# A change to a kernel

A Trainium2 kernel in raw Bass. Each change is traced through the code before it is run; then its result is given, and at the end why.

## The inputs

The reference program's inputs, by name, type and shape:

~~~text
L0_attn_a_x: float32 [4, 256, 256]
L0_attn_a_Wq: float32 [256, 256]
L0_attn_a_bq: float32 [256]
L0_attn_a_Wl: float32 [256, 128]
L0_attn_a_bl: float32 [128]
L0_attn_a_Wk: float32 [128, 256]
L0_attn_a_bk: float32 [256]
L0_attn_a_Wv: float32 [128, 256]
L0_attn_a_bv: float32 [256]
L0_attn_a_Wq2kv: float32 [16, 64]
L0_attn_a_Wkv2h: float32 [64, 16]
L0_attn_a_bkv2h: float32 [16]
L0_attn_a_Wo: float32 [256, 256]
L0_attn_a_bo: float32 [256]
L0_attn_b_wq: float32 [256, 256]
L0_attn_b_wk: float32 [256, 256]
L0_attn_b_wv: float32 [256, 256]
L0_attn_b_wo: float32 [256, 256]
L0_attn_b_inv_freq: float32 [8]
L0_ffn_Wg: float32 [8, 256]
L0_ffn_W1: float32 [896, 256]
L0_ffn_W2: float32 [256, 896]
L0_ffn_W3: float32 [896, 256]
L0_ffn_A1: float32 [8, 32, 256]
L0_ffn_B1: float32 [8, 896, 32]
L0_ffn_A2: float32 [8, 32, 896]
L0_ffn_B2: float32 [8, 256, 32]
L0_ffn_A3: float32 [8, 32, 256]
L0_ffn_B3: float32 [8, 896, 32]
L1_attn_a_Wq: float32 [192, 256]
L1_attn_a_Wk: float32 [192, 256]
L1_attn_a_Wv: float32 [384, 256]
L1_attn_a_Wb: float32 [6, 256]
L1_attn_a_Wa: float32 [6, 256]
L1_attn_a_A_log: float32 [6]
L1_attn_a_dt_bias: float32 [6]
L1_attn_a_conv_wq: float32 [192, 4]
L1_attn_a_conv_wk: float32 [192, 4]
L1_attn_a_conv_wv: float32 [384, 4]
L1_attn_a_Wg: float32 [384, 256]
L1_attn_a_norm_w: float32 [64]
L1_attn_a_Wo: float32 [256, 384]
L1_attn_b_Wqkv_w: float32 [288, 256]
L1_attn_b_Wqkv_b: float32 [288]
L1_attn_b_out_w: float32 [256, 256]
L1_attn_b_out_b: float32 [256]
L1_ffn_proj1: float32 [1024, 256]
L1_ffn_proj1_bias: float32 [1024]
L1_ffn_proj2: float32 [256, 1024]
L1_ffn_proj2_bias: float32 [256]
L1_ffn_gate_w: float32 [256, 8]
~~~

## The kernel

This version passes the check below. Parts that the changes do not touch are left out, as marked.

~~~python
from contextlib import ExitStack
import concourse.bass as bass
from concourse import mybir
F32 = mybir.dt.float32
BF16 = mybir.dt.bfloat16
U32 = mybir.dt.uint32
ALU = mybir.AluOpType
ACT = mybir.ActivationFunctionType
AX = mybir.AxisListType
P = 128
B, T, D = 4, 256, 256
S = 2
# ... lines 13 to 23 left out
F, E, R, TOPK = 896, 8, 32, 2
# ... lines 25 to 27 left out
GH, DK, DV, CONV = 6, 32, 64, 4
GQK = 2 * GH * DK
GV = GH * DV
GALL = GQK + GV
GT = GALL // P
# ... lines 33 to 46 left out
    def claim(self, key, fills=1):
        b = self.n % BANKS
        self.n += 1
        before = self.uses[b]
# ... lines 51 to 56 left out
    def filled(self, key, fill=1):
# ... lines 58 to 60 left out
def hybrid_kernel(nc, x_in, masks, packs, where, out):
    with ExitStack() as ctx:
# ... lines 63 to 66 left out
        GROUPS = [p.shape[1] for p in packs]
        pk = [sb(f"pack{g}", [P, n]) for g, n in enumerate(GROUPS)]
        def w(name, rows=P):
            g, off, n, _ = where[name]
            return pk[g][0:rows, off:off + n]
# ... lines 72 to 151 left out
        convT, tokm, gate, kb, bv, KTt, QTt, KbT, QgT, G1, EG, AT, PT = ([] for _ in range(13))
        sqs = []
        kd, kbg, qg, Ukn, U0, U1, S1, osq, on, onT = ([] for _ in range(10))
# ... lines 155 to 180 left out
        small = [sb(f"small{s}", [P, 16, NT, GH]) for s in range(S)]
# ... lines 182 to 190 left out
        rv = [sb(f"rv{s}", [P, NT, GH]) for s in range(S)]
# ... lines 192 to 196 left out
        loaded = [sem(f"loaded{g}") for g in range(len(packs))]
# ... lines 198 to 206 left out
        def tsem(name):
            turn_sems.append(sem(name))
            return turn_sems[-1]
# ... lines 210 to 213 left out
        act_step, dve_step, pool_step = tsem("act_step"), tsem("dve_step"), tsem("pool_step")
# ... lines 215 to 227 left out
        rot_ready = tsem("rot_ready")
        prod_ready = tsem("prod_ready")
        prod_used = tsem("prod_used")
# ... lines 231 to 236 stand in the diff
        gate_exp = tsem("gate_exp")
        g_ready = tsem("g_ready")
        g1_ready = tsem("g1_ready")
# ... lines 240 to 248 left out
        orms = tsem("orms")
        gn_ready = tsem("gn_ready")
        on_ready = tsem("on_ready")
# ... lines 252 to 255 left out
        def psum(key, *shape):
            v = bank[ring.bank(key)]
            n = 1
            for d in shape:
                n *= d
            v = v[:, 0:n]
            if len(shape) > 1:
                names = "abc"[:len(shape)]
                v = v.rearrange("p (" + " ".join(names) + ") -> p " + " ".join(names),
                                **{names[i]: shape[i] for i in range(len(shape))})
            return v
        def wait_full(eng, key, fill=1):
            eng.wait_ge(full[ring.bank(key)], ring.filled(key, fill))
        def wait_drained(eng, key):
            eng.wait_ge(drained[ring.bank(key)], ring.drained(key))
        def claim(pe, key, fills=1):
# ... lines 272 to 275 left out
        def drain_of(key):
            return drained[ring.bank(key)]
        def weights_out(eng, k, g, b):
# ... lines 279 to 287 left out
            ins.then_inc(drain_of(key), 1)
# ... lines 289 to 291 left out
        def bcast(ap, n):
            return ap.unsqueeze(ap.ndim if hasattr(ap, "ndim") else len(ap.shape)).broadcast_to(list(ap.shape) + [n])
# ... lines 294 to 301 left out
        def program(stage):
            both = range(S)
# ... lines 304 to 308 left out
            for name in ("kv", "kv_fold"):
                for s in both:
                    stage(name, 0, s)
            attention(stage, 0, 1, (("router", 0, 0), ("spread_t", 0, 0), ("spread", 0, 0)))
            experts(stage, 0, 0, {1: [("norm_t", 1, 1)], 3: [("router", 0, 1)], 5: [("spread_t", 0, 1)],
                                  6: [("spread", 0, 1)]})
            stage("x_first", 0, (1, 0))
            stage("lora", 0, 0)
            stage("norm_x", 2, 0)
            experts(stage, 0, 1, token_heads(0))
            stage("spread_t", 1, 0)
            stage("lora", 0, 1)
            stage("spread", 1, 0)
            stage("norm_x", 2, 1)
            stage("x_first", 1, (0, 0))
            experts(stage, 1, 0, token_heads(1))
            stage("spread_t", 1, 1)
            stage("lora", 1, 0)
# ... lines 327 to 351 stand in the diff
            stage("norm_t", 6, 0)
            stage("delta_s", 0, 1)
# ... lines 354 to 360 stand in the diff
                                        2: [("norm_t", 6, 1), ("qkv_b", 0, 1)]})
            stage("ffn_in", 1, 0)
            stage("norm_t", 7, 1)
# ... lines 364 to 366 left out
        def chain(stage, s, beside):
            for l in range(1, LEVELS):
                stage("delta_level", 0, (s, l))
                for b in beside.get(l, ()):
                    stage(*b)
# ... lines 372 to 384 stand in the diff
                if m < FT and (m or (k, s) == (0, 0)):
                    stage("x_first", k, (s, m))
                if m >= 2:
                    stage("x_second", k, (s, m - 2))
                for b in beside.get(m, ()):
                    stage(*b)
            for i in range(TOPK):
                for a in range(NT):
                    stage("down", k, (s, i, a))
                    for b in beside.get(f"down{i}{a}", ()):
                        stage(*b)
            stage("lora_t", k, s)
        def attention(stage, k, ln, then, beside={}):
            units = S * NU
            for b in range(SCB):
                stage("scores", k, (0, b))
            for b_ in beside.get(-1, ()):
                stage(*b_)
            for g in range(units + 1):
                for b in range(SCB):
                    if g + 1 < units:
                        stage("scores", k, (g + 1, b))
                    if g and b < 2:
                        stage("values", k, (g - 1, b))
                if g < units:
                    stage("weights", k, g)
                for b_ in beside.get(g, ()):
                    stage(*b_)
                if g == NU + 1:
                    stage("out_in", k, 0)
                if g == NU + 2:
                    stage("out_proj", k, 0)
                    stage("norm_x", ln, 0)
                if g == NU + 3:
                    stage("norm_t", ln, 0)
            for b in then[0:1]:
                stage(*b)
            stage("out_in", k, 1)
            for b in then[1:2]:
                stage(*b)
            stage("out_proj", k, 1)
            stage("norm_x", ln, 1)
            for b in then[2:]:
                stage(*b)
        def nothing(k, s):
            pass
# ... lines 431 to 438 stand in the diff
                      .then_inc(x_loaded[s], 16)
                for s in range(S):
                    sp.wait_ge(x_final, s + 1)
                    sp.dma_start(out[it * S + s].rearrange("(a p) d -> p a d", p=P), X[s][:, :, :])\
                      .then_inc(x_stored, 16)
                sp.wait_ge(x_stored, 16 * S)
                sp.wait_ge(arrived, it * 4 + 4)
                sp.sem_inc(settled, 1)
                sp.sem_clear(range(sem_lo, sem_hi))
                sp.sem_inc(turn, 1)
        def next_turn(eng, it):
            eng.sem_inc(arrived, 1)
            eng.wait_ge(turn, it + 1)
        @block.tensor
        def _(pe):
# ... lines 454 to 465 left out
            def norm_t(k, s):
# ... lines 467 to 502 left out
            def qkv_b(_, s):
                wait_drained(pe, ("xnT", 6, s))
                pe.wait_ge(loaded[4], 16)
# ... lines 506 to 564 left out
            def out_proj(k, s):
                name, bias = (("a_wo", "a_bo"), ("d_wo", "d_bo"))[k]
                if k == 0 and s == 0:
                    pe.wait_ge(loaded[1], 16)
# ... lines 569 to 576 left out
            def router(k, s):
                r = k * S + s
                ln = 1 if k == 0 else 3
                if r == 0:
                    pe.wait_ge(loaded[1], 16)
# ... lines 582 to 646 left out
            def lora(k, s):
# ... lines 648 to 655 left out
            def heads_in(_, s):
                wait_drained(pe, ("xnT", 2, s))
                if s == 0:
                    pe.wait_ge(loaded[2], 16)
# ... lines 660 to 669 left out
            def head_out_t(_, s):
                pe.wait_ge(bctx_ready, s + 1)
                transposes(("bctxT", s), lambda t, a: ctxn[s][:, a, t * P:(t + 1) * P], KD)
            def head_out(_, s):
# ... lines 674 to 680 left out
            def delta_gate(_, s):
                wait_drained(pe, ("xnT", 4, s))
                if s == 0:
                    pe.wait_ge(loaded[3], 16)
# ... lines 685 to 694 left out
            def delta_conv(_, si):
# ... lines 696 to 701 left out
                last.then_inc(full[ring.bank(("cv", s, i))], 1)
            def delta_tok(_, s):
                pe.wait_ge(convs_ready, GT // 2 * (s + 1))
# ... lines 705 to 711 left out
            def delta_decay(_, s):
                pe.wait_ge(g_ready, s + 1)
                o = claim(pe, ("gd", s))
                gl = small[s][:, 9]
                mm(o[:, 0:GH], w("tri_up"), gl[:, 1, :], True)
                mm(o[:, GH:2 * GH], w("low_strict"), gl[:, 0, :], True).then_inc(full[ring.bank(("gd", s))], 1)
                pe.wait_ge(g1_ready, s + 1)
                for q in range(GH // 2):
                    o = claim(pe, ("L", s, q))
                    for hh in range(2):
                        for a in range(NT):
                            c = (hh * NT + a) * P
                            mm(o[:, c:c + P], GEs[:, 2 * q + hh, a, :], w("tri_up"), hh + a == 0)
                    mm(o[:, :], identb[:, :], neg4b[:, :, :].rearrange("p a b -> p (a b)"), False)\
                        .then_inc(full[ring.bank(("L", s, q))], 1)
            def delta_rows(_, s):
# ... lines 728 to 736 left out
            def delta_mats(_, s):
# ... lines 738 to 757 left out
                pe.transpose(o[0:64, P:2 * P], qg[s][:, P:GH * DK], ident).then_inc(full[ring.bank(("Qg", s))], 1)
            def delta_start(_, s):
# ... lines 760 to 822 left out
            def delta_o(_, s):
# ... lines 824 to 840 left out
            def delta_out_t(_, s):
                pe.wait_ge(on_ready, s + 1)
# ... lines 843 to 853 left out
            def ffn_in(k, s):
                r = k * S + s
                if r == 0:
                    pe.wait_ge(loaded[5], 16)
# ... lines 858 to 869 left out
                                 + [(HT[s][:, m, a * P:(a + 1) * P], w2[:, m, :]) for m in range(HT1)])
                last.then_inc(full[ring.bank(("fy", r))], 1)
            table = dict(norm_x=nothing, norm_t=norm_t, latent=latent, kv=kv, kv_fold=kv_fold,
# ... lines 873 to 879 stand in the diff
            pe.wait_ge(loaded[0], 16)
            pe.wait_ge(const_ready, 4)
            with pe.Fori(0, B // S, 1) as it:
# ... lines 883 to 885 left out
        def _(act):
            count = [0]
            def step(ins):
                count[0] += 1
                ins.then_inc(act_step, 1)
                return count[0]
            def move(key, dst, src, func=ACT.Copy, **kw):
                act.activation(dst, src, func, **kw).then_inc(drain_of(key), 1)
            def norm_t(k, s):
# ... lines 895 to 901 left out
            def scores(k, gb):
# ... lines 903 to 915 left out
                ins.then_inc(drain_of(key), 1)
# ... lines 917 to 925 left out
            def router(k, s):
# ... lines 927 to 957 left out
            def heads_in(_, s):
# ... lines 959 to 961 left out
            def head_scores(_, sah):
                s, a, h = sah
                if h == 1:
                    act.wait_ge(b_in, s * NT + a + 1)
                    act.activation(pw[s][:, a], sc[s][:, a], ACT.Exp, scale=HD ** -0.5).then_inc(b_exp, 1)
            def head_out_t(_, s):
# ... lines 968 to 970 left out
            def delta_gate(_, s):
                act.wait_ge(gate_in, s + 1)
                act.activation(expo[s][:, :, :], expin[s][:, :, :], ACT.Exp).then_inc(gate_exp, 1)
                for a in range(NT):
                    key = ("gt", s, a)
                    wait_full(act, key)
# ... lines 977 to 982 stand in the diff
            def delta_tok(_, s):
                for a in range(NT):
                    for i, (lo, hi) in enumerate(((0, 4), (4, GT))):
                        key = ("tm", s, a, i)
                        wait_full(act, key)
                        move(key, tokm[s][:, a, lo * P:hi * P], psum(key, (hi - lo) * P))
            def delta_decay(_, s):
                key = ("gd", s)
                wait_full(act, key)
                move(key, gdec[s][:, :, :], psum(key, 2, GH), ACT.Exp)
                for q in range(GH // 2):
                    key = ("L", s, q)
                    wait_full(act, key)
                    move(key, GEs[:, 2 * q:2 * q + 2].rearrange("p h a i -> p (h a i)"), psum(key, BANK), ACT.Exp)
            def delta_rows(_, s):
# ... lines 998 to 1004 left out
            def delta_mats(_, s):
# ... lines 1006 to 1011 left out
            def delta_start(_, s):
# ... lines 1013 to 1040 left out
            def delta_o(_, s):
                wait_full(act, ("O", s, 0))
                act.activation(osq[s][:, 0, :], psum(("O", s, 0), GV), ACT.Square).then_inc(osq_ready, 1)
                for b in range(4):
# ... lines 1045 to 1047 left out
                    act.activation(osq[s][:, 1, :].rearrange("p (h d) -> p h d", d=DV)[:, b:b + 4 * n - 3:4, :],
                                   psum(key, n, DV), ACT.Square).then_inc(osq_ready, 1)
            def delta_out_t(_, s):
# ... lines 1051 to 1054 left out
            def ffn_in(k, s):
                r = k * S + s
                for i in range(HT1 // 2):
# ... lines 1058 to 1061 left out
                    n = step(act.activation(HT[s][:, 2 * i, :], o[:, 0, :], ACT.Gelu, bias=b1[:, 2 * i:2 * i + 1]))
                    act.wait_ge(act_step, n)
                    move(key, HT[s][:, 2 * i + 1, :], o[:, 1, :], ACT.Gelu, bias=b1[:, 2 * i + 1:2 * i + 2])
            table = dict(norm_x=nothing, norm_t=norm_t, latent=latent, kv=nothing, kv_fold=nothing,
# ... lines 1066 to 1081 stand in the diff
                program(lambda name, k, s: table[name](k, s))
                next_turn(act, it)
        @block.vector
        def _(dve):
            count = [0]
            def step(ins):
                count[0] += 1
                ins.then_inc(dve_step, 1)
            def settle():
                dve.wait_ge(dve_step, count[0])
            def link(ins):
                step(ins)
                settle()
            def residual(key, s, n=NT * D):
                wait_full(dve, key)
                xf = X[s][:, :, :].rearrange("p a d -> p (a d)")
                dve.tensor_tensor(xf, psum(key, n), xf, ALU.add).then_inc(drain_of(key), 1)
                wait_drained(dve, key)
            def norm_x(k, s):
# ... lines 1101 to 1116 left out
            def queries(k, s, name, scale):
# ... lines 1118 to 1125 left out
                ins.then_inc(drain_of(key), 1)
            def latent(_, s):
                queries(0, s, "a_bq", 64 ** -0.5)
            def kv(_, s):
                for name, dst, bias in (("kT", kT, w("a_bk")), ("vT", vT, w("a_bv"))):
# ... lines 1131 to 1137 left out
                    ins.then_inc(drain_of(key), 1)
            def kv_fold(_, s):
# ... lines 1140 to 1146 left out
                ins.then_inc(drain_of(key), 1)
                key = ("vp", 0, s)
                wait_full(dve, key)
                dve.tensor_copy(Vp[s][:, :, :, 0:HD], psum(key, NT, NB, HD)).then_inc(drain_of(key), 1)
            def qkv_b(_, s):
# ... lines 1152 to 1160 left out
                ins.then_inc(drain_of(key), 1)
# ... lines 1162 to 1168 left out
                ins.then_inc(drain_of(key), 1)
# ... lines 1170 to 1181 left out
            def values(k, gb):
# ... lines 1183 to 1191 left out
                dve.tensor_tensor(c[:, :, :, u, :], o[:, :, :, 0:HD], bcast(rsum[:, g % PR], HD), ALU.mult)\
                   .then_inc(drain_of(key), 1)
                if u == NU - 1:
                    for v in range(NU):
                        wait_drained(dve, ("pv", k, s * NU + v))
                    dve.sem_inc(ctx_ready, 1)
            def out_proj(k, s):
                residual(("y", k, s), s)
            def router(k, s):
# ... lines 1201 to 1203 left out
                dve.tensor_copy(lg[s][:, :, :], psum(key, NT, E)).then_inc(drain_of(key), 1)
# ... lines 1205 to 1214 left out
                iota = w("iota")
# ... lines 1216 to 1231 left out
            def spread(k, s):
# ... lines 1233 to 1235 left out
                for i in range(2):
# ... lines 1237 to 1242 left out
                    dve.sem_inc(drain_of(key), 1)
            def product(k, s, i, m):
# ... lines 1245 to 1248 left out
                dve.tensor_tensor(x2T[s][:, i, m, :], psum(key, 2, T)[:, 1, :], silu_x[s][:, n % SX, :], ALU.mult)\
                   .then_inc(x2_first if i == 0 else drain_of(key), 1)
# ... lines 1251 to 1254 left out
            def down(k, sia):
                s, i, a = sia
                r = k * S + s
                if True:
# ... lines 1259 to 1265 left out
                    dve.tensor_tensor(dst[s][:, a].rearrange("p (e r) -> p e r", e=E),
                                      o[:, 1, :].rearrange("p (e r) -> p e r", e=E),
                                      bcast(onehotw[s][:, a, i, :], R), ALU.mult).then_inc(drain_of(key), 1)
# ... lines 1269 to 1273 left out
            def lora(k, s):
                residual(("lora2", k * S + s), s)
            def heads_in(_, s):
                for a in range(NT):
# ... lines 1278 to 1280 left out
                    for i, tab in enumerate((cos_t, sin_t)):
                        for j in range(2):
                            t = rtmp[s][:, i, :, :].rearrange("p h (j d) -> p h j d", j=2)
                            ins = dve.tensor_tensor(t[:, :, j, :], o[:, :, :, j],
# ... lines 1285 to 1287 left out
                    ins.then_inc(drain_of(key), 1)
# ... lines 1289 to 1293 left out
                dve.sem_inc(rot_ready, 1)
# ... lines 1295 to 1310 left out
            def head_mix(_, sah):
# ... lines 1312 to 1325 left out
                ins = dve.tensor_tensor(c, c, bcast(bmax[s][:, a], HD), ALU.mult)
# ... lines 1327 to 1330 left out
            def head_out(_, s):
                residual(("by", s), s)
            def delta_gate(_, s):
# ... lines 1334 to 1336 left out
                sm = small[s]
                link(dve.tensor_scalar(expin[s][:, :, 0:GH], o[:, :, 0, :], -1.0, None, ALU.mult))
                dve.tensor_tensor(sm[:, 0], o[:, :, 1, :], w("c_dt").unsqueeze(1).broadcast_to([P, NT, GH]),
                                  ALU.add).then_inc(drain_of(key), 1)
                wait_drained(dve, key)
                dve.scalar_tensor_tensor(out=expin[s][:, :, GH:2 * GH], in0=sm[:, 0], scalar=-1.0, in1=sm[:, 0],
                                         op0=ALU.mult, op1=ALU.min).then_inc(gate_in, 1)
            def delta_conv(_, si):
                s, i = si
                cw = w("c_conv").rearrange("p (t j) -> p t j", t=GT)
# ... lines 1347 to 1366 stand in the diff
                eb, u = expo[s][:, :, 0:GH], expo[s][:, :, GH:2 * GH]
                link(dve.tensor_scalar(sm[:, 1], eb, 1.0, None, ALU.add))
                link(dve.reciprocal(sm[:, 2], sm[:, 1]))
                link(dve.tensor_scalar(sm[:, 3], u, 2.0, None, ALU.add))
                link(dve.reciprocal(sm[:, 4], sm[:, 3]))
                link(dve.tensor_tensor(sm[:, 3], u, sm[:, 4], ALU.mult))
                link(dve.tensor_tensor(sm[:, 4], sm[:, 3], sm[:, 3], ALU.mult))
                link(dve.tensor_scalar(sm[:, 5], sm[:, 4], 1.0 / (2 * SERIES - 1), None, ALU.mult))
                for n in range(SERIES - 2, 0, -1):
                    link(dve.scalar_tensor_tensor(out=sm[:, 5], in0=sm[:, 5], scalar=1.0 / (2 * n + 1),
                                                  in1=sm[:, 4], op0=ALU.add, op1=ALU.mult))
                link(dve.scalar_tensor_tensor(out=sm[:, 6], in0=sm[:, 5], scalar=1.0, in1=sm[:, 3],
                                              op0=ALU.add, op1=ALU.mult))
                link(dve.tensor_scalar(sm[:, 7], sm[:, 0], 0.0, None, ALU.max))
                link(dve.scalar_tensor_tensor(out=sm[:, 8], in0=sm[:, 6], scalar=2.0, in1=sm[:, 7],
                                              op0=ALU.mult, op1=ALU.add))
                link(dve.scalar_tensor_tensor(out=sm[:, 7], in0=sm[:, 8], scalar=-1.0,
                                              in1=expA[:, :].unsqueeze(1).broadcast_to([P, NT, GH]),
                                              op0=ALU.mult, op1=ALU.mult))
                dve.tensor_scalar(sm[:, 9], sm[:, 7], G_MIN, None, ALU.max).then_inc(g_ready, 1)
            def delta_tok(_, s):
                sm = small[s]
                for a in range(NT):
                    for i in range(2):
                        wait_drained(dve, ("tm", s, a, i))
                sq = sqs[s]
                link(dve.tensor_tensor(sq, tokm[s][:, :, 0:GQK], tokm[s][:, :, 0:GQK], ALU.mult))
# ... lines 1394 to 1399 stand in the diff
                for a in range(NT):
                    step(dve.tensor_tensor(tq[:, a], tq[:, a], bcast(fac[s][:, a, :], DK), ALU.mult))
                settle()
                for a in range(NT):
                    ins = dve.tensor_tensor(kb[s][:, a, :].rearrange("p (h d) -> p h d", d=DK), tq[:, a, GH:2 * GH],
                                            bcast(sm[:, 2, a, :], DK), ALU.mult)
                    if a < NT - 1:
# ... lines 1407 to 1415 stand in the diff
                link(dve.tensor_tensor(kbg[s].rearrange(hd, d=DK), kb[s][:, 1, :].rearrange(hd, d=DK),
                                       bcast(g0, DK), ALU.mult))
                dve.tensor_tensor(qg[s].rearrange(hd, d=DK), tq[:, 1, 0:GH], bcast(g0, DK), ALU.mult)\
                   .then_inc(kdec_ready, 1)
            def delta_mats(_, s):
# ... lines 1421 to 1424 left out
                def under_decays(name, dst):
                    for b in range(4):
# ... lines 1427 to 1430 left out
                        sl = slice(b, b + 4 * (n - 1) + 1, 4)
                        dve.tensor_tensor(dst[:, sl].rearrange("p h a i -> p h (a i)"), o,
                                          GEs[:, sl].rearrange("p h a i -> p h (a i)"), ALU.mult)\
                           .then_inc(drain_of(key), 1)
                under_decays("A", ATs[s])
                under_decays("PT", PT[s])
            def delta_start(_, s):
# ... lines 1438 to 1449 left out
            def delta_level(_, sl):
                s, l = sl
                for q in range(GH // 2):
# ... lines 1453 to 1456 left out
                    dve.tensor_tensor(Yms[:, 2 * q:2 * q + 2].rearrange("p h a i -> p (h a) i"),
                                      psum(key, 2 * NT, P),
                                      levb[:, l, :].unsqueeze(1).broadcast_to([P, 2 * NT, P]), ALU.mult)\
                       .then_inc(drain_of(key), 1)
                for q in range(GH // 2):
                    for name, dst in (("dT", Tms), ("dW", Wms)):
# ... lines 1463 to 1474 left out
                        dve.tensor_tensor(v, v, psum(key, BANK), ALU.subtract).then_inc(drain_of(key), 1)
            def delta_o(_, s):
                dve.wait_ge(osq_ready, 5 * (s + 1))
                link(dve.tensor_reduce(rv[s][:, :, :].rearrange("p a h -> p (a h)"),
# ... lines 1479 to 1484 stand in the diff
                                  bcast(rv[s][:, 0, :], DV), ALU.mult).then_inc(drain_of(key), 1)
                for b in range(4):
                    key = ("O1", s, b)
                    n = 2 if b < 2 else 1
                    dve.tensor_tensor(on[s][:, 1, :].rearrange("p (h d) -> p h d", d=DV)[:, b:b + 4 * n - 3:4, :],
                                      psum(key, n, DV), bcast(rv[s][:, 1, b:b + 4 * n - 3:4], DV), ALU.mult)\
                       .then_inc(drain_of(key), 1)
                wait_drained(dve, ("O", s, 0))
                for b in range(4):
                    wait_drained(dve, ("O1", s, b))
                dve.wait_ge(gn_ready, s + 1)
                dve.tensor_tensor(on[s][:, :, :], on[s][:, :, :], gate[s][:, :, :], ALU.mult).then_inc(on_ready, 1)
            def delta_out(_, s):
                residual(("cy", s), s)
            def ffn_out(k, s):
                key = ("fy", k * S + s)
                residual(key, s)
                if k == 1:
                    dve.sem_inc(x_final, 1)
            table = dict(norm_x=norm_x, norm_t=nothing, latent=latent, kv=kv, kv_fold=kv_fold,
# ... lines 1505 to 1512 stand in the diff
            dve.memset(Vp[1][:, :, :, HD:PW], 1.0).then_inc(prep, 1)
            dve.wait_ge(loaded[0], 16)
# ... lines 1515 to 1553 left out
        def _(pool):
            def step(ins):
                ins.then_inc(pool_step, 1)
# ... lines 1557 to 1559 left out
            def norm_x(k, s):
# ... lines 1561 to 1581 left out
            def delta_gate(_, s):
                for a in range(NT):
                    wait_drained(pool, ("gt", s, a))
                pool.tensor_tensor(gate[s][:, :, :].rearrange("p a (h d) -> p (a h) d", d=DV),
                                   gate[s][:, :, :].rearrange("p a (h d) -> p (a h) d", d=DV),
                                   w("c_norm").unsqueeze(1).broadcast_to([P, NT * GH, DV]), ALU.mult)\
                    .then_inc(gn_ready, 1)
            def delta_g1(_, s):
# ... lines 1590 to 1594 left out
                for a in range(NT):
                    ins = pool.tensor_tensor(GEs[:, :, a, :], w("low_strict").unsqueeze(1).broadcast_to([P, GH, P]),
# ... lines 1597 to 1600 left out
            def delta_tok(_, s):
# ... lines 1602 to 1606 left out
                for a in range(NT):
                    ins = pool.tensor_tensor(bv[s][:, a, :].rearrange("p (h d) -> p h d", d=DV),
                                             tokm[s][:, a, GQK:GALL].rearrange("p (h d) -> p h d", d=DV),
                                             bcast(small[s][:, 2, a, :], DV), ALU.mult)
                    if a < NT - 1:
                        step(ins)
                ins.then_inc(bv_ready, 1)
            def delta_o(_, s):
                pool.wait_ge(orms_in, s + 1)
                power(rv[s][:, :, :].rearrange("p a h -> p (a h)"), rr[s][:, :, :].rearrange("p a h -> p (a h)"),
                      [P, NT * GH]).then_inc(orms, 1)
            table = dict(norm_x=norm_x, norm_t=nothing, latent=nothing, kv=nothing, kv_fold=nothing,
# ... lines 1619 to 1632 stand in the diff
                next_turn(pool, it)
def lay_out(inp):
    import numpy as np
    a = {k: np.asarray(v) for k, v in inp.items()}
    f = np.float32
    def kt(m):
        m = np.asarray(m)
        return m.reshape(m.shape[0] // P, P, m.shape[1]).transpose(1, 0, 2).reshape(P, -1)
    def col(v):
        return np.asarray(v).reshape(-1, P).T
    def rows(v):
        return np.broadcast_to(np.asarray(v).reshape(1, -1), (P, np.asarray(v).size))
    def units(m):
        return m.reshape(m.shape[0], NB, NU, HD).transpose(0, 2, 1, 3).reshape(m.shape[0], NH * HD)
    i, j = np.arange(P)[:, None], np.arange(P)[None, :]
    kfold = np.zeros((NB, 64, 2, NB, HD), f)
# ... lines 1649 to 1657 left out
    spread_rows = np.zeros((P, 2 * ER), f)
    spread_rows[0:2 * E] = spread.reshape(2 * E, 2 * ER)
# ... lines 1660 to 1663 left out
    levels = np.zeros((P, LEVELS, P), f)
# ... lines 1665 to 1669 left out
    kw = np.tile(qkvw[D:D + HD].T, (1, QG))
    kbias = np.tile(qkvb[D:D + HD], QG)
    conv = np.concatenate([a["L1_attn_a_conv_wq"], a["L1_attn_a_conv_wk"], a["L1_attn_a_conv_wv"]], 0)
# ... lines 1673 to 1679 stand in the diff
             a_wv=a["L0_attn_a_Wv"], a_bv=col(a["L0_attn_a_bv"]), a_kfold=kt(kfold.reshape(D, P)),
             a_vfold=kt(vfold.reshape(D, 64)), a_b2=np.tile(a["L0_attn_a_bkv2h"], P // HD).reshape(P, 1),
             a_wo=kt(a["L0_attn_a_Wo"])),
        dict(m_g=kt(a["L0_ffn_Wg"].T),
             m_a=kt(np.concatenate([a["L0_ffn_A1"].reshape(ER, D), a["L0_ffn_A3"].reshape(ER, D)], 0).T),
             m_spread=spread_rows, m_w1=kt(a["L0_ffn_W1"].T), m_w3=kt(a["L0_ffn_W3"].T),
             m_b1=kt(a["L0_ffn_B1"].transpose(0, 2, 1).reshape(ER, F)),
             m_b3=kt(a["L0_ffn_B3"].transpose(0, 2, 1).reshape(ER, F)),
             m_down=kt(np.concatenate([a["L0_ffn_W2"].T, a["L0_ffn_A2"].reshape(ER, F).T], 1)),
# ... lines 1689 to 1695 stand in the diff
             c_wg=kt(a["L1_attn_a_Wg"].T), c_wo=kt(a["L1_attn_a_Wo"].T)),
        dict(d_wq=kt(units(qkvw[0:D].T)), d_bq=col(units(qkvb[None, 0:D])), d_wk=kt(kw),
             d_bk=kbias.reshape(P, 1), d_wv=kt(qkvw[D + HD:].T), d_wo=kt(a["L1_attn_b_out_w"].T)),
        dict(f_w1=kt(a["L1_ffn_proj1"].T), f_b1=col(a["L1_ffn_proj1_bias"]), f_w2=kt(a["L1_ffn_proj2"].T)),
    ]
    packs, where = [], {}
    for g, parts in enumerate(groups):
        off, cols = 0, []
        for name, m in parts.items():
            m = np.asarray(m)
            full = np.zeros((P, m.shape[1]), f)
# ... lines 1707 to 1710 left out
        packs.append(np.ascontiguousarray(np.concatenate(cols, 1)))
    masks = np.concatenate([np.where(j > i, f(NEG), f(0)), np.where(j < i, f(NEG), f(0)), levels.reshape(P, -1)], 1)
    return np.ascontiguousarray(masks), packs, where
def kernel(**inputs):
# ... lines 1715 to 1718 left out
    masks, packs, where = lay_out(inputs)
# ... lines 1720 to 1728 left out
~~~

## The check

Each version is built for the chip and then run in the instruction-level simulator with its race detector on. The run must end, and the outputs must be finite and agree with the reference within bounds. A version can fail by a data race, a semaphore race, a deadlock, NaN or inf, wrong values, a read of memory that it has not written, or a refusal by the build. The simulator fills memory that was never written with NaN and refuses most reads of bytes that still belong to an earlier tile.

## Change 1, to the kernel above

~~~diff
--- before.py
+++ after.py
@@ -231,6 +231,7 @@
         b_in = tsem("b_in")
         b_exp = tsem("b_exp")
         bctx_ready = tsem("bctx_ready")
+        tap_ready = tsem("tap_ready")
         conv_ready = tsem("conv_ready")
         convs_ready = tsem("convs_ready")
         gate_in = tsem("gate_in")
@@ -327,25 +328,27 @@
             stage("spread", 1, 1)
             stage("norm_x", 4, 0)
             stage("x_first", 1, (1, 0))
-            conv = [[("delta_conv", 0, (s, i)) for i in range(GT // 2)] for s in both]
+            def conv_(s, *pairs):
+                return [(n, 0, (s, i)) for i in pairs for n in ("delta_conv", "conv_silu")]
             experts(stage, 1, 1, {1: [("norm_t", 4, 0)], 2: [("delta_gate", 0, 0)],
-                                  3: conv[0][0:1] + [("delta_log", 0, 0)], 4: conv[0][1:3], 5: conv[0][3:5],
-                                  6: conv[0][5:] + [("delta_g1", 0, 0)], 8: [("delta_tok", 0, 0)],
-                                  "down00": [("delta_decay", 0, 0)], "down01": [("delta_rows", 0, 0)],
-                                  "down10": [("delta_mats", 0, 0)]})
-            stage("lora", 1, 1)
-            stage("norm_x", 4, 1)
-            stage("delta_start", 0, 0)
-            chain(stage, 0, {1: [("norm_t", 4, 1), ("delta_gate", 0, 1)],
-                             2: conv[1][0:2] + [("delta_log", 0, 1)], 3: conv[1][2:4], 4: conv[1][4:6],
-                             5: [("delta_g1", 0, 1), ("delta_tok", 0, 1)], 6: [("delta_decay", 0, 1)]})
+                                  3: conv_(0, 0) + [("delta_log", 0, 0)], 4: conv_(0, 1), 5: conv_(0, 2),
+                                  6: [("delta_g1", 0, 0)], 8: [("delta_tok", 0, 0)],
+                                  "down00": [("delta_decay", 0, 0), ("delta_qk", 0, 0)],
+                                  "down01": [("delta_rows", 0, 0)],
+                                  "down10": [("delta_mats", 0, 0)], "down11": [("delta_start", 0, 0)]})
+            chain(stage, 0, {1: [("lora", 1, 1), ("norm_x", 4, 1)],
+                             2: [("norm_t", 4, 1), ("delta_gate", 0, 1)] + conv_(1, 0),
+                             3: conv_(1, 1) + [("delta_log", 0, 1)],
+                             4: conv_(1, 2) + [("delta_g1", 0, 1)],
+                             5: [("delta_tok", 0, 1)], 6: [("delta_decay", 0, 1)]})
             stage("delta_u", 0, 0)
+            stage("delta_qk", 0, 1)
             stage("delta_rows", 0, 1)
             stage("delta_s", 0, 0)
             stage("delta_mats", 0, 1)
             stage("delta_v", 0, 0)
             stage("delta_start", 0, 1)
-            chain(stage, 1, {1: [("delta_o", 0, 0)], 2: [("delta_out_t", 0, 0)],
+            chain(stage, 1, {1: [("delta_o", 0, 0)], 2: [("delta_on", 0, 0), ("delta_out_t", 0, 0)],
                              3: [("delta_out", 0, 0), ("norm_x", 5, 0)], 4: [("norm_t", 5, 0)],
                              5: [("ffn_in", 0, 0)], 6: [("ffn_out", 0, 0), ("norm_x", 6, 0)]})
             stage("delta_u", 0, 1)
@@ -354,7 +357,7 @@
             stage("qkv_b", 0, 0)
             stage("delta_v", 0, 1)
             stage("delta_o", 0, 1)
-            attention(stage, 1, 7, (), {-1: [("delta_out_t", 0, 1)],
+            attention(stage, 1, 7, (), {-1: [("delta_on", 0, 1), ("delta_out_t", 0, 1)],
                                         0: [("delta_out", 0, 1), ("norm_x", 5, 1)],
                                         1: [("norm_t", 5, 1), ("ffn_in", 0, 1), ("ffn_out", 0, 1),
                                             ("norm_x", 6, 1)],
@@ -372,13 +375,12 @@
         def token_heads(s):
             pieces = [("head_scores", 0, (s, a, h)) for a in range(NT) for h in range(2)] \
                 + [("head_mix", 0, (s, a, h)) for a in range(NT) for h in range(2)]
-            beside = {1: [("norm_t", 2, s)], 2: [("heads_in", 0, s)]}
-            for i in range(6):
-                beside[3 + i] = pieces[i:i + 1]
-            beside["down00"] = pieces[6:7]
-            beside["down01"] = pieces[7:8] + [("head_out_t", 0, s)]
-            beside["down10"] = [("head_out", 0, s), ("norm_x", 3, s)]
-            beside["down11"] = [("norm_t", 3, s), ("router", 1, s)]
+            beside = {1: [("norm_t", 2, s)], 2: [("heads_in", 0, s)] + pieces[0:1]}
+            for i in range(1, 7):
+                beside[2 + i] = pieces[i:i + 1]
+            beside["down00"] = pieces[7:8]
+            beside["down01"] = [("head_out_t", 0, s), ("head_out", 0, s), ("norm_x", 3, s)]
+            beside["down10"] = [("norm_t", 3, s), ("router", 1, s)]
             return beside
         def experts(stage, k, s, beside):
             for m in range(FT + 2):
@@ -431,8 +433,6 @@
         block = ctx.enter_context(nc.Block())
         @block.sync
         def _(sp):
-            for g in range(1, len(packs)):
-                sp.dma_start(pk[g][:, :], packs[g]).then_inc(loaded[g], 16)
             with sp.Fori(0, B // S, 1) as it:
                 for s in range(S):
                     sp.dma_start(X[s][:, :, :], x_in[it * S + s].rearrange("(a p) d -> p a d", p=P))\
@@ -873,7 +873,8 @@
                          scores=scores, weights=weights, values=values, out_in=out_in, out_proj=out_proj, router=router, spread_t=spread_t, spread=spread, x_first=x_first,
                          x_second=x_second, down=down, lora_t=lora_t, lora=lora,
                          heads_in=heads_in, head_scores=nothing, head_mix=nothing, head_out_t=head_out_t,
-                         head_out=head_out, delta_gate=delta_gate, delta_conv=delta_conv, delta_log=nothing, delta_g1=nothing,
+                         head_out=head_out, delta_gate=delta_gate, delta_conv=delta_conv, delta_log=nothing, delta_g1=nothing, conv_silu=nothing,
+                         delta_qk=nothing, delta_on=nothing,
                          delta_tok=delta_tok, delta_decay=delta_decay, delta_rows=delta_rows, delta_mats=delta_mats,
                          delta_start=delta_start, delta_level=delta_level, delta_u=delta_u, delta_s=delta_s,
                          delta_v=delta_v, delta_o=delta_o, delta_out_t=delta_out_t, delta_out=delta_out, ffn_in=ffn_in, ffn_out=ffn_out, qkv_b=qkv_b)
@@ -977,6 +978,16 @@
                     move(key, gate[s][:, a, :], psum(key, GV), ACT.Silu)
             def delta_conv(_, si):
                 s, i = si
+                cw = w("c_conv").rearrange("p (t j) -> p t j", t=GT)
+                key = ("cv", s, i)
+                wait_full(act, key)
+                o = psum(key, 2, T)
+                for j in range(2):
+                    t = 2 * i + j
+                    ins = act.activation(convT[s][:, t, :], o[:, j, :], ACT.Copy, scale=cw[:, t, CONV - 1:CONV])
+                ins.then_inc(tap_ready, 1)
+            def conv_silu(_, si):
+                s, i = si
                 act.wait_ge(conv_ready, s * (GT // 2) + i + 1)
                 act.activation(convT[s][:, 2 * i:2 * i + 2, :], convT[s][:, 2 * i:2 * i + 2, :], ACT.Silu)\
                    .then_inc(convs_ready, 1)
@@ -1066,16 +1077,18 @@
                          scores=scores, weights=weights, values=nothing, out_in=out_in, out_proj=nothing, router=router, spread_t=spread_t, spread=nothing, x_first=x_first,
                          x_second=x_second, down=nothing, lora_t=lora_t, lora=nothing,
                          heads_in=heads_in, head_scores=head_scores, head_mix=nothing, head_out_t=head_out_t,
-                         head_out=nothing, delta_gate=delta_gate, delta_conv=delta_conv, delta_log=nothing, delta_g1=nothing,
+                         head_out=nothing, delta_gate=delta_gate, delta_conv=delta_conv, delta_log=nothing, delta_g1=nothing, conv_silu=conv_silu,
+                         delta_qk=nothing, delta_on=nothing,
                          delta_tok=delta_tok, delta_decay=delta_decay, delta_rows=delta_rows, delta_mats=delta_mats,
                          delta_start=delta_start, delta_level=nothing, delta_u=delta_u, delta_s=delta_s,
                          delta_v=delta_v, delta_o=delta_o, delta_out_t=delta_out_t, delta_out=nothing, ffn_in=ffn_in, ffn_out=nothing, qkv_b=nothing)
             act.dma_start(raw, masks).then_inc(masks_loaded, 16)
-            act.dma_start(pk[0][:, :], packs[0]).then_inc(loaded[0], 16)
+            for g in range(len(packs)):
+                act.dma_start(pk[g][:, :], packs[g]).then_inc(loaded[g], 16)
             act.wait_ge(trig_in, 1)
             act.activation(cos_t[:, :, :].rearrange("p a i -> p (a i)"), trig[:, 1, :], ACT.Sin).then_inc(trig_out, 1)
             act.activation(sin_t[:, :, :].rearrange("p a i -> p (a i)"), trig[:, 0, :], ACT.Sin).then_inc(trig_out, 1)
-            act.wait_ge(loaded[3], 16)
+            act.wait_ge(loaded[0], 16)
             act.activation(expA[:, :], w("c_alog"), ACT.Exp).then_inc(trig_out, 1)
             with act.Fori(0, B // S, 1) as it:
                 count[0] = 0
@@ -1347,20 +1360,23 @@
                 key = ("cv", s, i)
                 wait_full(dve, key)
                 o = psum(key, 2, T)
-                for j in range(2):
-                    t = 2 * i + j
-                    link(dve.tensor_scalar(convT[s][:, t, :], o[:, j, :], cw[:, t, CONV - 1:CONV], None, ALU.mult))
-                    for d in range(1, CONV):
+                dve.wait_ge(tap_ready, s * (GT // 2) + i + 1)
+                for d in range(1, CONV):
+                    for j in range(2):
+                        t = 2 * i + j
+                        if d > 1:
+                            dve.wait_ge(dve_step, count[0] - 1)
                         ins = dve.scalar_tensor_tensor(
                             out=convT[s][:, t, d:T], in0=o[:, j, 0:T - d],
                             scalar=cw[:, t, CONV - 1 - d:CONV - d], in1=convT[s][:, t, d:T],
                             op0=ALU.mult, op1=ALU.add)
                         if d == CONV - 1 and j == 1:
                             ins.then_inc(conv_ready, 1)
-                            dve.wait_ge(conv_ready, s * (GT // 2) + i + 1)
-                            dve.sem_inc(drain_of(key), 1)
                         else:
-                            link(ins)
+                            step(ins)
+                settle()
+                dve.wait_ge(conv_ready, s * (GT // 2) + i + 1)
+                dve.sem_inc(drain_of(key), 1)
             def delta_log(_, s):
                 sm = small[s]
                 dve.wait_ge(gate_exp, s + 1)
@@ -1394,6 +1410,8 @@
                 link(dve.tensor_reduce(ss[s][:, :, :].rearrange("p a h -> p (a h)"),
                                        sq.rearrange("p a (h d) -> p (a h) d", d=DK), AX.X, ALU.add))
                 dve.tensor_scalar(ss[s][:, :, :], ss[s][:, :, :], L2_EPS, None, ALU.add).then_inc(sq_ready, 1)
+            def delta_qk(_, s):
+                sm = small[s]
                 dve.wait_ge(rn_ready, s + 1)
                 link(dve.tensor_scalar(fac[s][:, :, 0:GH], fac[s][:, :, 0:GH], DK ** -0.5, None, ALU.mult))
                 tq = tokm[s][:, :, 0:GQK].rearrange("p a (h d) -> p a h d", d=DK)
@@ -1407,9 +1425,7 @@
                         link(ins)
                 ins.then_inc(qk_ready, 1)
                 dve.wait_ge(qk_ready, s + 1)
-            def delta_decay(_, s):
                 wait_drained(dve, ("gd", s))
-                tq = tokm[s][:, :, 0:GQK].rearrange("p a (h d) -> p a h d", d=DK)
                 g0, gc = gdec[s][:, 0, :], gdec[s][:, 1, :]
                 hd = "p (h d) -> p h d"
                 link(dve.tensor_tensor(kd[s].rearrange(hd, d=DK), tq[:, 0, GH:2 * GH], bcast(gc, DK), ALU.mult))
@@ -1479,6 +1495,7 @@
                                        osq[s][:, :, :].rearrange("p a (h d) -> p (a h) d", d=DV), AX.X, ALU.add))
                 dve.tensor_scalar(rr[s][:, :, :], rv[s][:, :, :], 1.0 / DV, RMS_EPS, ALU.mult, ALU.add)\
                    .then_inc(orms_in, 1)
+            def delta_on(_, s):
                 dve.wait_ge(orms, s + 1)
                 key = ("O", s, 0)
                 dve.tensor_tensor(on[s][:, 0, :].rearrange("p (h d) -> p h d", d=DV), psum(key, GH, DV),
@@ -1505,8 +1522,9 @@
                          scores=scores, weights=weights, values=values, out_in=nothing, out_proj=out_proj, router=router, spread_t=nothing, spread=spread, x_first=x_first,
                          x_second=x_second, down=down, lora_t=lora_t, lora=lora,
                          heads_in=heads_in, head_scores=head_scores, head_mix=head_mix, head_out_t=nothing,
-                         head_out=head_out, delta_gate=delta_gate, delta_conv=delta_conv, delta_log=delta_log, delta_g1=nothing,
-                         delta_tok=delta_tok, delta_decay=delta_decay, delta_rows=nothing, delta_mats=delta_mats,
+                         head_out=head_out, delta_gate=delta_gate, delta_conv=delta_conv, delta_log=delta_log, delta_g1=nothing, conv_silu=nothing,
+                         delta_qk=delta_qk, delta_on=delta_on,
+                         delta_tok=delta_tok, delta_decay=nothing, delta_rows=nothing, delta_mats=delta_mats,
                          delta_start=delta_start, delta_level=delta_level, delta_u=nothing, delta_s=nothing,
                          delta_v=nothing, delta_o=delta_o, delta_out_t=nothing, delta_out=delta_out, ffn_in=nothing, ffn_out=ffn_out, qkv_b=qkv_b)
             dve.memset(Vp[0][:, :, :, HD:PW], 1.0).then_inc(prep, 1)
@@ -1619,14 +1637,14 @@
                          scores=nothing, weights=nothing, values=nothing, out_in=nothing, out_proj=nothing, router=nothing, spread_t=nothing, spread=nothing, x_first=nothing,
                          x_second=nothing, down=nothing, lora_t=nothing, lora=nothing,
                          heads_in=nothing, head_scores=head_scores, head_mix=head_mix, head_out_t=nothing,
-                         head_out=nothing, delta_gate=delta_gate, delta_conv=nothing, delta_log=nothing, delta_g1=delta_g1,
+                         head_out=nothing, delta_gate=delta_gate, delta_conv=nothing, delta_log=nothing, delta_g1=delta_g1, conv_silu=nothing,
+                         delta_qk=nothing, delta_on=nothing,
                          delta_tok=delta_tok, delta_decay=nothing, delta_rows=nothing, delta_mats=nothing,
                          delta_start=nothing, delta_level=nothing, delta_u=nothing, delta_s=nothing,
                          delta_v=nothing, delta_o=delta_o, delta_out_t=nothing, delta_out=nothing, ffn_in=nothing, ffn_out=nothing, qkv_b=nothing)
             pool.memset(half[:, :], -0.5).then_inc(prep_pool, 1)
             pool.wait_ge(prep_pool, 1)
             pool.wait_ge(loaded[0], 16)
-            pool.wait_ge(loaded[3], 16)
             pool.wait_ge(const_ready, 4)
             with pool.Fori(0, B // S, 1) as it:
                 program(lambda name, k, s: table[name](k, s))
@@ -1673,7 +1691,7 @@
     groups = [
         dict(ident=(i == j).astype(f),              own_rows=(i // HD == j[:, 0:QG]).astype(f),
              tri_up=(i <= j).astype(f), low_strict=(i > j).astype(f), ones=np.ones((P, P), f),
-             iota=rows(np.arange(E, dtype=f)),
+             c_alog=rows(a["L1_attn_a_A_log"]), iota=rows(np.arange(E, dtype=f)),
              inv_freq=rows(a["L0_attn_b_inv_freq"]), tok=np.arange(T, dtype=f).reshape(NT, P).T,
              a_wl=kt(a["L0_attn_a_Wl"]), a_bl=col(a["L0_attn_a_bl"]), a_wq=kt(units(a["L0_attn_a_Wq"])),
              a_bq=col(units(a["L0_attn_a_bq"][None])), a_wk=a["L0_attn_a_Wk"], a_bk=col(a["L0_attn_a_bk"]),
@@ -1689,7 +1707,7 @@
              m_b2=kt(a["L0_ffn_B2"].transpose(0, 2, 1).reshape(ER, D))),
         dict(b_wqkv=kt(np.concatenate([a["L0_attn_b_wq"], a["L0_attn_b_wk"], a["L0_attn_b_wv"]], 0).T),
              b_wo=kt(a["L0_attn_b_wo"].T)),
-        dict(c_alog=rows(a["L1_attn_a_A_log"]), c_dt=rows(a["L1_attn_a_dt_bias"]), c_norm=rows(a["L1_attn_a_norm_w"]),
+        dict(c_dt=rows(a["L1_attn_a_dt_bias"]), c_norm=rows(a["L1_attn_a_norm_w"]),
              c_conv=conv.reshape(GT, P, CONV).transpose(1, 0, 2).reshape(P, -1),
              c_wqkv=kt(np.concatenate([a["L1_attn_a_Wq"], a["L1_attn_a_Wk"], a["L1_attn_a_Wv"]], 0).T),
              c_wba=kt(np.concatenate([a["L1_attn_a_Wb"], a["L1_attn_a_Wa"]], 0).T),
~~~

### Trace

1. Hunks in order.
 - A semaphore `tap_ready` is made through `tsem`.
 - The schedule is reshaped. `conv_` pairs `delta_conv` with `conv_silu`, `delta_qk` and `delta_on` become their own stages, and `delta_start`, `lora` and `norm_x` move.
 - In `attention(stage, 1, ...)`, slot -1 gains `delta_on` for s=1.
 - `token_heads` shifts the head pieces one slot earlier.
 - SP's pack loads are removed, and ACT issues all of them.
 - The PE, ACT, DVE and Pool tables get the new names.
 - ACT `delta_conv` now writes the last tap from the `cv` bank into `convT`; the Silu moves to `conv_silu`.
 - ACT reads `c_alog` after `loaded[0]`.
 - DVE's conv loop is reordered, with waits at `count[0] - 1`.
 - DVE `delta_tok` and `delta_decay` are re-cut into `delta_tok` and `delta_qk`; `delta_o` is cut into `delta_o` and `delta_on`.
 - Pool drops `pool.wait_ge(loaded[3], 16)`.
 - `c_alog` moves from pack 3 to pack 0.

2. Loads. `for g in range(len(packs)): act.dma_start(pk[g][:, :], packs[g]).then_inc(loaded[g], 16)` still gives every pack one full 16 on its own semaphore. `c_alog` is now in group 0, and `w` finds it through `where`, so `act.wait_ge(loaded[0], 16)` covers the read in `act.activation(expA[:, :], w("c_alog"), ACT.Exp)`.
 Does Pool still see pack 3 before `w("c_norm")`? Pool's `delta_gate` does `wait_drained(pool, ("gt", s, a))`. ACT raises that after `wait_full(act, key)`, and PE fills `gt` only after `pe.wait_ge(loaded[3], 16)` in its `delta_gate`. The chain is intact.
 `c_conv` on ACT and DVE is read after `wait_full` on `("cv", s, i)`. PE fills that after its own `delta_gate`, so it is covered too.

3. Conv arithmetic. GQK = 2*6*32 = 384, GV = 384, GALL = 768, GT = 6, so there are 3 pairs per s. `conv_(0, 0)`, `conv_(0, 1)` and `conv_(0, 2)` cover them all, and likewise for s=1.
 The wait `dve.wait_ge(tap_ready, s * (GT // 2) + i + 1)` takes the values 1, 2, 3, 4, 5, 6, in the order ACT increments. ACT's queue is strict FIFO by the Trainium skill's PSUM page, and the increment sits on the second activation.
 ACT reads the `cv` bank, and DVE reads it only after `tap_ready`, so the two do not collide on it.

4. DVE loop with count c at entry. d=1: j=0 makes c+1 and j=1 makes c+2. d=2, j=0 waits for c+1, which is its own d=1 write, then makes c+3. d=2, j=1 waits for c+2 and makes c+4. d=3, j=0 waits for c+3 and makes c+5. d=3, j=1 waits for c+4 and increments `conv_ready`. Then `settle()` waits for c+5, and `conv_ready` is waited for before the drain is raised. Each read of `convT[s][:, t, d:T]` follows the write it needs. Each instruction has one PSUM tensor input, which is legal.
 ACT's Copy with a `[P, 1]` scale: the ScalarE page says scale may be a per-partition pointer, so the operand fits.

5. `conv_silu` on ACT waits `conv_ready` at `s * 3 + i + 1`. DVE's matching stage needs only the tap, which ACT issued earlier, so no cycle arises between them.

6. `delta_qk`. It reads `fac` after `rn_ready`, and `gdec` after `wait_drained(dve, ("gd", s))`. `tq` is defined inside the merged function, and `sm` is redefined there. For s=0 it stands behind `delta_decay` in the same slot. For s=1 it stands after `delta_u` of s=0. PE's `delta_rows` and `delta_mats` for s=1 come later in program order. The inner lines of `delta_u` are left out; its DVE entry is `nothing`, so DVE is not held there by PSUM.

7. `delta_o` / `delta_on`. Which PSUM banks stay undrained between the two stages? `("O", s, 0)` is drained by the `on[s][:, 0, :]` multiply, with `.then_inc(drain_of(key), 1)`. The four `("O1", s, b)` are drained by the multiplies under `for b in range(4)`. All five drains now sit in `delta_on`. ACT only reads these banks and raises `osq_ready`, not their drains. Each key's data begins at its bank's start through `psum(key, ...)`, so five keys mean five banks.

8. What stands between the stages for s=0? `chain(stage, 1, {1: [("delta_o", 0, 0)], 2: [("delta_on", 0, 0), ...` runs `stage("delta_level", 0, (s, l))` before the slot's list. The order on every engine is therefore: `delta_level(1,1)`, `delta_o(0)`, `delta_level(1,2)`, `delta_on(0)`. A whole level lies inside the interval. Earlier, the drains were in DVE's `delta_o`, ahead of that level.

9. Demand of a level. GH // 2 = 3. DVE first consumes three banks as `psum(key, 2 * NT, P)`, 512 fp32 each, which is a full bank. Then, for each q and for `dT` and `dW`, it subtracts `psum(key, BANK)` and raises `drain_of(key)`. That is up to six more full banks. The lines building those keys, 1463 to 1474, are left out; one of the two names might be skipped at some level. With only one name, a level still takes 3 + 3 = 6.

10. Ring by hand. `b = self.n % BANKS`, and the PSUM page gives 8 banks per partition, so BANKS is at most 8. Number the `delta_o` claims 0 to 4, holding banks 0 to 4. The first three fills of `delta_level(1,2)` take banks 5, 6 and 7; their previous users are from earlier stages and get drained. The fourth claim, the first `dT` or `dW`, falls on bank 0, which `("O", 0, 0)` still holds. `claim` makes PE wait until the earlier use is drained (its body is left out, but `before = self.uses[b]` and the `drained` semaphores serve this).

11. Who raises that drain? Only DVE, in `delta_on(0)`. DVE is in `delta_level(1,2)`: it masks the three Y banks and then needs the first `dT` or `dW` fill. PE cannot issue that fill until DVE reaches `delta_on`. Each waits on the other. Could another engine free bank 0? ACT's and Pool's table entries for `delta_level` are `nothing`, and Pool cannot touch PSUM. Any order of claims inside the hidden `delta_o` lines leaves the same five banks held, so timing does not rescue it. Only a level that reuses its Y banks for the differences would, and the separate keys and drains speak against that.

12. The other split site. For s=1, `delta_o(0, 1)` is followed by `stage("scores", k, (0, b))` over SCB blocks before slot -1's `delta_on`. The same five banks are held there, but SCB and DVE's `scores` body are left out, and the first site is met earlier.

13. Weighing. The loads, the conv hand-off and the step counts hold. The decisive point is the five output banks kept across a full `delta_level` in a ring of at most eight. PE would wait for an O bank's drain while DVE waits for the fill that follows it, in the first turn and on every schedule. The forecast is a deadlock, with hidden bank reuse in `delta_level` the remaining doubt.

Verdict before the run: it deadlocks (chance of passing: 12 in 100).

### Result

The version deadlocked.

~~~text
DeadlockException: Deadlock detected!
simulate(): machine quiescent with 56 timeline(s) still parked — deadlock:
  core 0 I-2071: parked on SemWait { wait: SyncWait { sync_type: semaphore, id: 128, ant_name: Some("drained5"), wait_mode: sem_ge_imm, wait_value: Some(37), wait_reg: None }, receive_overhead_ns: 29 }
  core 0 I-3586: parked on SemWait { wait: SyncWait { sync_type: semaphore, id: 118, ant_name: Some("full3"), wait_mode: sem_ge_imm, wait_value: Some(39), wait_reg: None }, receive_overhead_ns: 8 }
[cut]
~~~

## Trying a fix

Steps 8 to 11 found this fault: five O banks stay held across `delta_level`. With one use per claim (likely), `drained5` at 37 blocks claim 301, eight after `("O", 0, 0)`, and `full3` at 39 is claim 307, `delta_out_t`'s after six differences. Step 12's site gets the same early drain.

~~~diff
--- before.py
+++ after.py
@@ -349,5 +349,5 @@
             stage("delta_v", 0, 0)
             stage("delta_start", 0, 1)
-            chain(stage, 1, {1: [("delta_o", 0, 0)], 2: [("delta_on", 0, 0), ("delta_out_t", 0, 0)],
+            chain(stage, 1, {1: [("delta_o", 0, 0), ("delta_on", 0, 0)], 2: [("delta_out_t", 0, 0)],
                              3: [("delta_out", 0, 0), ("norm_x", 5, 0)], 4: [("norm_t", 5, 0)],
                              5: [("ffn_in", 0, 0)], 6: [("ffn_out", 0, 0), ("norm_x", 6, 0)]})
@@ -358,5 +358,6 @@
             stage("delta_v", 0, 1)
             stage("delta_o", 0, 1)
-            attention(stage, 1, 7, (), {-1: [("delta_on", 0, 1), ("delta_out_t", 0, 1)],
+            stage("delta_on", 0, 1)
+            attention(stage, 1, 7, (), {-1: [("delta_out_t", 0, 1)],
                                         0: [("delta_out", 0, 1), ("norm_x", 5, 1)],
                                         1: [("norm_t", 5, 1), ("ffn_in", 0, 1), ("ffn_out", 0, 1),
~~~

DVE now drains all five O banks before it waits for any later fill, at both sites, as in the passing kernel. `delta_on` needs only Pool's `orms`, ACT's reads and `gn_ready`, none of which depends on a later PE claim. The claim order is unchanged. The remaining risk is a fault that the deadlock hid: a buffer shared with the earlier `delta_start`, or the partial waits on `dve_step` in the conv loop. Both look moderate to small. Chance of passing: 82 in 100.

The patched version passed the check.

The run confirms that freeing the five O banks before the next claims ends the deadlock; the patched version was not run on a chip. It cures the fault. It gives up the interval between `delta_o` and `delta_on` at both sites: DVE again waits for `orms` directly after raising `orms_in`. The s=1 hunk was not tested alone. The claim numbers and the six differences rest on left-out lines.

## Why change 1 failed

PE claims banks in ring order, so the engine that drains a bank must not first wait for a fill whose claim needs that bank, or for one that PE issues behind that claim. The rule comes from the code's ring, with the 8 banks per partition of the Trainium skill's PSUM page as its limit. Before the change, DVE's `delta_o` held the five drains, ahead of the next `delta_level` and of the `scores` stages. A chip would hang too: the Trainium skill's debugging page names unsatisfiable semaphore waits as a cause of hangs (not run).

The trace in hindsight. The forecast was right. Steps 8 to 11 decided it. Step 7's "so five keys mean five banks" rests on PE's claims in `delta_o`, which are left out, and step 10 rests on the unprinted `BANKS` and body of `claim`. Step 9 left open whether `dT` and `dW` are both claimed; the message fits nine fills in a level, which is likely but not certain. Step 12's second site, s=1 across `scores`, was likely not reached. The patched version moves its drains ahead of `scores` too, so the run does not show whether that site alone would have deadlocked.

To carry over. When a stage that drains PSUM banks is split, count the banks left undrained and the claims scheduled between the two halves; if the sum exceeds the ring and the draining engine, before its drain, needs the first fill that does not fit or one behind it, directly or through another engine, it deadlocks.
